# A change to a kernel

A Trainium2 kernel in raw Bass. Each change is traced through the code before it is run; then its result is given, and at the end why.

## The inputs

From the reference program:

~~~python
kernel_name = 'mk_conv_preact_d1_conv_nchw384_9683d1'
_drawn_inputs = setup_inputs
def setup_inputs(seed: int = 0):
    np.random.seed(seed)
    _w = jnp.asarray
    def _rec_inputs():
        import jax
        import jax.numpy as jnp
        _gk = jax.random.key(seed)
        x = -0.0002221 + 1 * jax.random.normal(jax.random.fold_in(_gk, 1), (16, 384, 64, 64), jnp.float32)
        return x
    x = _rec_inputs()
    def _L0_conv_setup():
        import jax, jax.numpy as jnp
        import numpy as np
        DIM = 384
        HEAD_DIM = 32
        NUM_HEADS = DIM // HEAD_DIM
        DOWN = 2
        EPS = 1e-12
        def conv1x1(x, w, b):
            y = jnp.einsum('oc,bchw->bohw', w, x)
            if b is not None:
                y = y + b[None, :, None, None]
            return y
        key = jax.random.key(seed)
        ks = jax.random.split(key, 7)
        s = 1.0 / np.sqrt(DIM)
        x = jax.random.normal(ks[0], (16, DIM, 64, 64), dtype=jnp.float32)
        qk_w = jax.random.normal(ks[1], (2 * DIM, DIM), dtype=jnp.float32) * s
        qk_b = jax.random.normal(ks[2], (2 * DIM,), dtype=jnp.float32) * 0.02
        v_w = jax.random.normal(ks[3], (DIM, DIM), dtype=jnp.float32) * s
        v_b = jax.random.normal(ks[4], (DIM,), dtype=jnp.float32) * 0.02
        proj_w = jax.random.normal(ks[5], (DIM, DIM), dtype=jnp.float32) * s
        proj_b = jax.random.normal(ks[6], (DIM,), dtype=jnp.float32) * 0.02
        temperature = jnp.ones((NUM_HEADS, 1, 1), dtype=jnp.float32)
        return {'x': x, 'qk_w': qk_w, 'qk_b': qk_b, 'v_w': v_w, 'v_b': v_b, 'proj_w': proj_w, 'proj_b': proj_b, 'temperature': temperature}
    _L0_conv_all = _L0_conv_setup()
    _L0_conv_in = {k: v for k, v in _L0_conv_all.items() if k in ('qk_w', 'qk_b', 'v_w', 'v_b', 'proj_w', 'proj_b', 'temperature', )}
    del _L0_conv_all
    return {
        "x": x,
        "L0_conv_qk_w": _L0_conv_in["qk_w"],
        "L0_conv_qk_b": _L0_conv_in["qk_b"],
        "L0_conv_v_w": _L0_conv_in["v_w"],
        "L0_conv_v_b": _L0_conv_in["v_b"],
        "L0_conv_proj_w": _L0_conv_in["proj_w"],
        "L0_conv_proj_b": _L0_conv_in["proj_b"],
        "L0_conv_temperature": _L0_conv_in["temperature"],
    }
def setup_inputs(seed=0):
    import zlib
    import numpy as np
    out = dict(_drawn_inputs(seed))
    spreads = {'L0_conv_temperature': (1.0, 0.6)}
    factors = {'L0_conv_qk_w': 36.521, 'L0_conv_qk_b': 64.0, 'L0_conv_v_b': 22.959}
    for name, (base, spread) in spreads.items():
        noise = np.random.default_rng([zlib.crc32(name.encode()), seed]).standard_normal(out[name].shape)
        drawn = base * np.exp(spread * noise) if base else spread * noise
        out[name] = jnp.asarray(drawn.astype(out[name].dtype))
    for name, factor in factors.items():
        out[name] = (out[name] * factor).astype(out[name].dtype)
    return out
~~~

## The kernel

This version passes the check below. Parts that the changes do not touch are left out, as marked.

~~~python
from contextlib import ExitStack
import concourse.bass as bass
from concourse import mybir
F32 = mybir.dt.float32
F32R = mybir.dt.float32r
I32 = mybir.dt.int32
ALU = mybir.AluOpType
ACT = mybir.ActivationFunctionType
AX = mybir.AxisListType
P = 128
HEAD = 32
POOL = 2
GROUPS = 32
GN_EPS = 1e-5
NORM_EPS = 1e-12
MASKED = -1e30
RSQRT_MAGIC = float(0x5F3759DF)
def conv_attention_program(nc, x, qk_w, qk_b, v_w, v_b, proj_w, proj_b, temperature, out):
    B, C, H, W = x.shape
    NT = C // P
    HW = H * W
    CH = 512
    NCH = HW // CH
    NPOS = HW // (POOL * POOL)
    PCH = NPOS // NCH
    UNITS = NCH * NT
    GP = (C // GROUPS) // NT
    XSLOTS = 2 * NCH
    CG = C + 2
    KQ = 2 * P
    assert PCH == P and NT == 3 and C % GROUPS == 0 and B % 2 == 0 and NCH == 8
    xv = x.rearrange("b (p t) h w -> b p t (h w)", t=NT)
    ov = out.rearrange("b (p t) h w -> b p t (h w)", t=NT)
    POOL_AT = {0: 0, 4: 1, 6: 2, 8: 3, 10: 4, 13: 5, 16: 6, 19: 7}
    SHIFT_AT = 2
    SQUARES_AT = {3: 0, 5: 1, 8: 2, 11: 3, 14: 4, 17: 5, 20: 6, 22: 7}
    TURN_AT = {4: 0, 6: 1, 8: 2, 11: 3, 13: 4, 17: 5, 20: 6, 22: 7}
    GRAM_AT = {6: 0, 8: 1, 10: 2, 13: 3, 15: 4, 19: 5, 22: 6}
    with ExitStack() as ctx:
        def sb(name, shape, dt=F32):
            return ctx.enter_context(nc.sbuf_tensor(name, shape, dt))
        def sem(name):
            return ctx.enter_context(nc.semaphore(name))
        xs = sb("xs", [P, XSLOTS, NT * CH])
        x_hi = sb("x_hi", [P, 2, NT, CH], F32R)
        x_lo = sb("x_lo", [P, 2, NT, CH], F32R)
        staged = sb("staged", [P, 2, NT, CH])
        wT_hi = sb("wT_hi", [P, NT, NT, KQ], F32R)
        wT_lo = sb("wT_lo", [P, NT, NT, KQ], F32R)
        wv_hi = sb("wv_hi", [P, NT, NT, P], F32R)
        wv_lo = sb("wv_lo", [P, NT, NT, P], F32R)
        wpT = sb("wpT", [P, NT, C])
        pooled = sb("pooled", [P, 2, NT * PCH])
        m_hi = sb("m_hi", [P, 2, NT, C], F32R)
        m_lo = sb("m_lo", [P, 2, NT, C], F32R)
        g_hi = sb("g_hi", [P, NT, CG], F32R)
        g_lo = sb("g_lo", [P, NT, CG], F32R)
        xT_hi = sb("xT_hi", [P, 2, CG], F32R)
        xT_lo = sb("xT_lo", [P, 2, CG], F32R)
        t_hi = sb("t_hi", [P, 2, NT, KQ + 4], F32R)
        t_lo = sb("t_lo", [P, 2, NT, KQ + 4], F32R)
        work = sb("work", [P, 3 * C])
        ident = sb("ident", [P, P])
        own_head = sb("own_head", [P, P])
        group_avg = sb("group_avg", [P, P])
        squares = sb("squares", [P, NT * CH], mybir.dt.bfloat16)
        bv_split = sb("bv_split", [P, NT, 2], F32R)
        small = sb("small", [P, 100])
        st = work[:, 0:C].rearrange("p (b e) -> p b e", b=NT)
        key_rows = work[:, C:3 * C].rearrange("p (v b e) -> p v b e", v=2, b=NT)
        query_rows = work[:, C:2 * C].rearrange("p (b e) -> p b e", b=NT)
        gram_raw = work[:, 0:C]
        logits = work[:, 2 * C:3 * C].rearrange("p (b e) -> p b e", b=NT)
        attn = work[:, 0:C].rearrange("p (b e) -> p b e", b=NT)
        m_full = work[:, :].rearrange("p (t o) -> p t o", t=NT)
        cursor = [0]
        def cols(n):
            a = cursor[0]
            cursor[0] += n
            return small[:, a:a + n]
        neg_shift = cols(2)
# ... lines 82 to 114 left out
        main_bank = [ctx.enter_context(nc.psum_tensor(f"main{i}", [P, CH], F32)) for i in range(3)]
        gram_a, gram_b, bank_c, bank_d, bank_f = [
            ctx.enter_context(nc.psum_tensor(n, [P, CH], F32))
# ... lines 118 to 132 left out
        vec_step = sem("vec_step")
# ... lines 134 to 146 left out
        group_done = sem("group_done")
# ... lines 148 to 175 left out
        def wait_count(eng, semaphore, value):
            if isinstance(value, int) and value <= 0:
                return
            eng.wait_ge(semaphore, value)
        class Step:
            def __init__(self, b, parity, half):
                self.b, self.parity, self.half = b, parity, half
        def fixed(b):
            return Step(b, b % 2, b // 2)
        def following(s, n):
            return Step(s.b + n, (s.parity + n) % 2, s.half + (s.parity + n) // 2)
        def pair(i):
            return Step(2 * i + 1, 1, i), Step(2 * i + 2, 0, i + 1)
        def slot(s, j):
            return NCH * s.parity + j
        def gram_parts(g):
            return ((g[:, 0, :], gram_a[:, 0:CG]), (g[:, 1, P:CG], gram_b[:, 0:CG - P]),
                    (g[:, 2, 2 * P:CG], gram_b[:, CG - P:2 * CG - 3 * P]),
                    (g[:, 1, 0:P], bank_d[:, 0:P]), (g[:, 2, 0:2 * P], bank_d[:, P:3 * P]))
# ... lines 195 to 198 left out
        SMALL_LOADS = 4 + 2 + 1 + 1
        WEIGHTS_AFTER = 3
        block = ctx.enter_context(nc.Block())
        @block.sync
        def _(sp):
            def load(s, j):
                sp.dma_start(xs[:, slot(s, j), :].rearrange("p (t n) -> p t n", t=NT),
                             xv[bass.ds(s.b, 1), :, :, j * CH:(j + 1) * CH].rearrange(
                                 "a p t n -> p (a t) n")).then_inc(x_loaded[slot(s, j)], 16)
            def store(s, j):
                sp.wait_ge(evacuated, UNITS * s.b + NT * (j + 1))
                sp.dma_start(ov[bass.ds(s.b, 1), :, :, j * CH:(j + 1) * CH].rearrange(
                    "a p t n -> p (a t) n"), staged[:, j % 2, :, :]).then_inc(out_stored[j % 2], 16)
            def reload(s, j):
                n = following(s, (j + 1) // NCH)
                sp.wait_ge(lo_ready, NCH * s.b + j + 2)
                load(following(n, 2), (j + 1) % NCH)
            def step(s, reloads):
                for j in range(NCH):
                    if j < reloads:
                        reload(s, j)
                    store(s, j)
# ... lines 221 to 259 left out
        def _(pe):
            def three_passes(dst, lhs, rhs, start, stop, skip=False):
                nc.tensor.matmul(dst, lhs[0], rhs[0], start=start, stop=False, skip_group_check=skip)
                nc.tensor.matmul(dst, lhs[0], rhs[1], start=False, stop=False, skip_group_check=skip)
                return nc.tensor.matmul(dst, lhs[1], rhs[0], start=False, stop=stop, skip_group_check=skip)
            def unit(s, u):
# ... lines 266 to 268 left out
                if o == 0:
                    pe.wait_ge(lo_ready, NCH * s.b + j + 1)
                wait_count(pe, evacuated, UNITS * s.b + u - 2)
                for t in range(NT):
                    last = three_passes(
# ... lines 274 to 277 left out
            def shift(s):
                pe.wait_ge(chunk_sum_ready, s.b + 1)
                wait_count(pe, xT_lo_ready, NCH * s.b)
                nc.tensor.matmul(bank_f[:, 0:1], group_avg[:, :], chunk_sum, start=True, stop=True)\
                    .then_inc(shift_done, 1)
            def turn(s, j):
                pe.wait_ge(centred, NCH * s.b + j + 1)
                n = s.b - 1
                if j == 3:
                    wait_count(pe, s_read, NT * n + 2)
                if j == 4:
                    wait_count(pe, s_read, NT * n + 3)
                if j == 5:
                    wait_count(pe, query_rows_ready, n + 1)
                if j == 6:
                    wait_count(pe, p1_lo_ready, NT * n + 3)
                if j == 7:
                    wait_count(pe, m_scaled, NT * n + 3)
                wait_count(pe, xT_lo_ready, NCH * s.b + j)
                for t in range(NT):
                    last = nc.tensor.transpose(bank_f[:, t * P:(t + 1) * P],
                                               pooled[:, j % 2, t * PCH:(t + 1) * PCH], ident[:, :])
                last.then_inc(turned, 1)
            def gram(s, c):
                pe.wait_ge(xT_lo_ready, NCH * s.b + c + 1)
                if c == 0:
                    wait_count(pe, g_lo_ready, s.b)
                h, l = xT_hi[:, c % 2, :], xT_lo[:, c % 2, :]
                first, final = c == 0, c == NCH - 1
                three_passes(gram_a[:, 0:CG], (h[:, 0:P], l[:, 0:P]), (h[:, 0:CG], l[:, 0:CG]), first, final)
                three_passes(gram_b[:, 0:CG - P], (h[:, P:2 * P], l[:, P:2 * P]),
                             (h[:, P:CG], l[:, P:CG]), first, final, skip=True)
                three_passes(gram_b[:, CG - P:2 * CG - 3 * P], (h[:, 2 * P:3 * P], l[:, 2 * P:3 * P]),
                             (h[:, 2 * P:CG], l[:, 2 * P:CG]), False, final, skip=True)\
                    .then_inc(gram_done, 1)
            def intake(s, u):
                if u == SHIFT_AT:
                    shift(s)
                if u in GRAM_AT:
                    gram(s, GRAM_AT[u])
                if u in TURN_AT:
                    turn(s, TURN_AT[u])
            def group_stats(s):
                pe.wait_ge(stats_ready, s.b + 1)
                wait_count(pe, bias_ready, s.b)
                nc.tensor.matmul(bank_c[:, 0:2], group_avg[:, :], mv, start=True, stop=True)\
                    .then_inc(group_done, 1)
            def turn_gram(s):
                pe.wait_ge(gram_raw_ready, s.b + 1)
                wait_count(pe, m_scaled, NT * s.b)
                for k in range(NT):
                    last = nc.tensor.transpose(bank_d[:, k * P:(k + 1) * P], gram_raw[:, k * P:(k + 1) * P],
                                               ident[:, :])
                last.then_inc(gram_turned, 1)
            def t_block(s, blk):
                if blk == 0:
                    pe.wait_ge(g_lo_ready, s.b + 1)
                else:
                    pe.wait_ge(t_lo_ready, NT * s.b + blk)
                for i, dst in enumerate((bank_c[:, 0:KQ], bank_c[:, KQ:2 * KQ], bank_d[:, 0:KQ])):
                    for k in range(NT):
                        last = three_passes(dst, (g_hi[:, k, i * P:(i + 1) * P], g_lo[:, k, i * P:(i + 1) * P]),
                                            (wT_hi[:, k, blk, :], wT_lo[:, k, blk, :]), k == 0, k == NT - 1)
                last.then_inc(t_done, 1)
# ... lines 342 to 347 left out
                    pe.wait_ge(xT_lo_ready, turns)
                buf = blk % 2
                for w0, dst, c0 in ((0, bank_f[:, 0:KQ + 4], 0), (P, bank_f[:, KQ + 4:KQ + 8 + P], P)):
                    for k in range(NT):
                        last = three_passes(dst, (wT_hi[:, k, blk, w0:w0 + P], wT_lo[:, k, blk, w0:w0 + P]),
                                            (t_hi[:, buf, k, c0:KQ + 4], t_lo[:, buf, k, c0:KQ + 4]),
                                            k == 0, k == NT - 1)
                last.then_inc(s_done, 1)
            def turn_scores(s, turns):
                pe.wait_ge(s_scaled, s.b + 1)
                for src, bank in ((st, bank_c), (key_rows[:, 0, :, :], bank_d), (key_rows[:, 1, :, :], bank_f)):
                    if bank is bank_f and turns is not None:
                        pe.wait_ge(xT_lo_ready, turns)
                    for blk in range(NT):
                        last = nc.tensor.transpose(bank[:, blk * P:(blk + 1) * P], src[:, blk, :], ident[:, :])
                last.then_inc(s_turned, 1)
            def fold_proj(s, turns):
                pe.wait_ge(attn_ready, s.b + 1)
                for blk, bank in enumerate((bank_c, bank_d, bank_f)):
                    if bank is bank_f and turns is not None:
                        pe.wait_ge(xT_lo_ready, turns)
                    nc.tensor.matmul(bank[:, 0:C], attn[:, blk, :], wpT[:, blk, :], start=True, stop=True)\
                        .then_inc(p1_done, 1)
            def fold_value(s, turns):
                pe.wait_ge(p1_lo_ready, NT * (s.b + 1))
                for t, bank in enumerate((bank_c, bank_d, bank_f)):
                    if bank is bank_f and turns is not None:
                        pe.wait_ge(xT_lo_ready, turns)
                    for blk in range(NT):
                        last = three_passes(bank[:, 0:C], (wv_hi[:, blk, t, :], wv_lo[:, blk, t, :]),
                                            (g_hi[:, blk, 0:C], g_lo[:, blk, 0:C]), blk == 0, blk == NT - 1)
                    last.then_inc(m_done, 1)
                pe.wait_ge(m_scaled, NT * s.b + 1)
                for o in range(NT):
                    for blk in range(NT):
                        for part, g in enumerate((g_hi, g_lo)):
                            last = nc.tensor.matmul(bank_c[:, 2 * o:2 * o + 2], g[:, blk, o * P:(o + 1) * P],
                                                    bv_split[:, blk, :], start=(blk == 0 and part == 0),
                                                    stop=(blk == NT - 1 and part == 1))
                last.then_inc(bias_done, 1)
            def chain(s, u, with_intake=True):
                def turns(j):
                    return NCH * (s.b + 1) + j + 1 if with_intake else None
                if u == 0:
                    gram(s, NCH - 1)
                if u == 1:
                    group_stats(s)
                if u == 2:
                    turn_gram(s)
                if u == 6:
                    t_block(s, 0)
                if u == 7:
                    t_block(s, 1)
                if u == 9:
                    s_block(s, 0, turns(2))
                    t_block(s, 2)
                if u == 10:
                    s_block(s, 1, turns(2))
                if u == 12:
                    s_block(s, 2, turns(3))
                if u == 15:
                    turn_scores(s, turns(4))
                if u == 18:
                    fold_proj(s, turns(5))
                if u == 21:
                    fold_value(s, turns(6))
            def weights():
                pe.wait_ge(raw_loaded, 16 * 3)
                for n in range(NT * NT):
                    blk, t = divmod(n, NT)
                    if n >= 3:
                        pe.wait_ge(w_lo_ready, n - 2)
                    for half, row in ((0, NT + blk), (1, blk)):
                        last = nc.tensor.transpose(main_bank[n % 3][:, half * P:(half + 1) * P],
                                                   raw_qk[:, row, :].rearrange("p (c t) -> p t c", t=NT)[:, t, :],
                                                   ident[:, :])
                    last.then_inc(w_transposed, 1)
                for blk in range(NT):
                    for t in range(NT):
                        last = nc.tensor.transpose((bank_c, bank_d)[blk % 2][:, t * P:(t + 1) * P],
                                                   raw_p[:, t, blk * P:(blk + 1) * P], ident[:, :])
                    last.then_inc(w_transposed, 1)
                    if blk == 0:
                        pe.wait_ge(w_lo_ready, NT * NT)
                    pe.wait_ge(w_hi_ready, NT * NT + blk)
            pe.wait_ge(consts_ready, 3)
            pe.wait_ge(columns_ready, 2)
            for j in range(NCH):
                if j == 0:
                    shift(fixed(0))
                if j == WEIGHTS_AFTER:
                    weights()
                turn(fixed(0), j)
                if j >= 1:
                    gram(fixed(0), j - 1)
            pe.wait_ge(w_hi_ready, NT * NT + NT)
            for u in range(UNITS):
                intake(fixed(1), u)
                chain(fixed(0), u)
            def step(s, with_chain=True, with_intake=True):
                for u in range(UNITS):
                    if with_intake:
                        intake(following(s, 2), u)
                    if with_chain:
                        chain(following(s, 1), u, with_intake)
                    unit(s, u)
            step(fixed(0))
            with pe.Fori(0, (B - 4) // 2) as i:
                for s in pair(i):
                    step(s)
            step(fixed(B - 3))
            step(fixed(B - 2), with_intake=False)
            step(fixed(B - 1), with_chain=False, with_intake=False)
        @block.scalar
        def _(act):
            def split_hi(s, j):
                act.wait_ge(x_loaded[slot(s, j)], 16 * (s.half + 1))
                if j < 2:
                    act.wait_ge(mean_ready, s.b + 1)
                wait_count(act, unit_done, UNITS * s.b + NT * (j - 1))
                nc.scalar.activation(x_hi[:, j % 2, :, :].rearrange("p t n -> p (t n)"), xs[:, slot(s, j), :],
                                     ACT.Identity, bias=negmean[:, s.parity:s.parity + 1]).then_inc(hi_ready, 1)
            def evacuate(s, u):
                j, o = divmod(u, NT)
                if u == 0:
                    act.wait_ge(bias_ready, s.b + 1)
                if o == 0:
                    wait_count(act, out_stored[j % 2], 16 * ((NCH // 2) * s.b + j // 2))
                act.wait_ge(unit_done, UNITS * s.b + u + 1)
                nc.scalar.activation(staged[:, j % 2, o, :], main_bank[u % 3][:, :], ACT.Identity,
                                     bias=bias[:, NT * s.parity + o:NT * s.parity + o + 1]).then_inc(evacuated, 1)
            def take_squares(s, j):
                act.wait_ge(x_loaded[slot(s, j)], 16 * (s.half + 1))
                if j == 0:
                    act.wait_ge(shift_ready, s.b + 1)
                    wait_count(act, stats_ready, s.b)
                wait_count(act, squares_taken, NCH * s.b + j)
                nc.scalar.activation(squares[:, :], xs[:, slot(s, j), :], ACT.Square,
                                     bias=neg_shift[:, s.parity:s.parity + 1],
                                     accum_out=sum_squares[:, j:j + 1]).then_inc(squares_taken, 1)
            def xT_high(s, j):
                act.wait_ge(turned, NCH * s.b + j + 1)
                wait_count(act, gram_done, NCH * s.b + j - 1)
                nc.scalar.activation(xT_hi[:, j % 2, 0:C], bank_f[:, 0:C], ACT.Copy).then_inc(xT_hi_ready, 1)
            def intake(s, u):
                if u in TURN_AT:
                    xT_high(s, TURN_AT[u])
            def gram_off_diagonal(s):
                act.wait_ge(sums_read, s.b + 1)
                wait_count(act, m_ready, NT * s.b)
                nc.scalar.activation(gram_raw[:, 0:2 * P], gram_a[:, P:3 * P], ACT.Copy)
                nc.scalar.activation(gram_raw[:, 2 * P:3 * P], gram_b[:, P:2 * P], ACT.Copy)\
                    .then_inc(gram_raw_ready, 1)
# ... lines 501 to 513 left out
            def t_high(s, blk):
                act.wait_ge(t_done, NT * s.b + blk + 1)
                if blk == 2:
                    act.wait_ge(s_done, NT * s.b + 1)
                nc.scalar.activation(t_hi[:, blk % 2, 0:2, 0:KQ], bank_c[:, :].rearrange("p (i c) -> p i c", i=2),
                                     ACT.Copy, scale=rstd)
                nc.scalar.activation(t_hi[:, blk % 2, 2, 0:KQ], bank_d[:, 0:KQ], ACT.Copy, scale=rstd)\
                    .then_inc(t_hi_ready, 1)
            def scale_query_rows(s):
                act.wait_ge(s_turned, s.b + 1)
                for blk in range(NT):
                    last = nc.scalar.activation(query_rows[:, blk, :], bank_f[:, blk * P:(blk + 1) * P], ACT.Copy,
                                                scale=eff_bias[:, NT + blk:NT + blk + 1])
                last.then_inc(query_rows_ready, 1)
            def exps(s):
                act.wait_ge(logits_ready, s.b + 1)
                for blk in range(NT):
                    last = nc.scalar.activation(attn[:, blk, :], logits[:, blk, :], ACT.Exp,
                                                bias=neg_max[:, blk:blk + 1], accum_out=exp_sum[:, blk:blk + 1])
                last.then_inc(exp_done, 1)
            def p1_high(s):
                for blk, bank in enumerate((bank_c, bank_d, bank_f)):
                    act.wait_ge(p1_done, NT * s.b + blk + 1)
                    nc.scalar.activation(g_hi[:, blk, 0:C], bank[:, 0:C], ACT.Copy).then_inc(p1_hi_ready, 1)
            def scale_m(s):
                for t, bank in enumerate((bank_c, bank_d, bank_f)):
                    act.wait_ge(m_done, NT * s.b + t + 1)
                    nc.scalar.activation(m_full[:, t, :], bank[:, 0:C], ACT.Copy, scale=rstd).then_inc(m_scaled, 1)
            def m_high(s):
                for t in range(NT):
                    act.wait_ge(m_full_ready, NT * s.b + t + 1)
                    nc.scalar.activation(m_hi[:, s.parity, t, :], m_full[:, t, :], ACT.Copy).then_inc(m_hi_ready, 1)
            def chain(s, u):
                if u == 0:
                    gram_off_diagonal(s)
                if u == 3:
                    gram_high(s)
                if u == 6:
                    t_high(s, 0)
                if u == 7:
                    t_high(s, 1)
                if u == 9:
                    t_high(s, 2)
                if u == 15:
                    scale_query_rows(s)
                if u == 17:
                    exps(s)
                if u == 18:
                    p1_high(s)
                if u == 21:
                    scale_m(s)
                    m_high(s)
            act.dma_start(raw_qk, qk_w.rearrange("(k p) c -> p k c", p=P)).then_inc(raw_loaded, 16)
            act.dma_start(raw_v, v_w.rearrange("(k p) c -> p k c", p=P)).then_inc(raw_loaded, 16)
            act.dma_start(raw_p, proj_w.rearrange("(p t) d -> p t d", t=NT)).then_inc(raw_loaded, 16)
            with nc.allow_non_contiguous_dma(reason="a few hundred single words, once"):
                for hh in range(4):
                    act.dma_start(temp[HEAD * hh:HEAD * (hh + 1), :],
                                 temperature.rearrange("(b h) x y -> h (b x y)", h=4)[hh:hh + 1, :]
                                 .to_broadcast([HEAD, NT])).then_inc(small_loaded, 16)
                for k in range(2):
                    act.dma_start(kq_bias[:, 1 - k, :], qk_b[k * C:(k + 1) * C].rearrange("(b p) -> p b", p=P))\
                        .then_inc(small_loaded, 16)
                act.dma_start(bv, v_b.rearrange("(b p) -> p b", p=P)).then_inc(small_loaded, 16)
                act.dma_start(bp, proj_b.rearrange("(p t) -> p t", t=NT)).then_inc(small_loaded, 16)
            def weights():
                for n in range(NT * NT):
                    blk, t = divmod(n, NT)
                    act.wait_ge(w_transposed, n + 1)
                    nc.scalar.activation(wT_hi[:, t, blk, :], main_bank[n % 3][:, 0:KQ], ACT.Copy)\
                        .then_inc(w_hi_ready, 1)
                for blk in range(NT):
                    act.wait_ge(w_transposed, NT * NT + blk + 1)
                    nc.scalar.activation(wpT[:, blk, :], (bank_c, bank_d)[blk % 2][:, 0:C], ACT.Copy)\
                        .then_inc(w_hi_ready, 1)
                for blk in range(NT):
                    nc.scalar.activation(wv_hi[:, blk, :, :], raw_v[:, blk, :].rearrange("p (c t) -> p t c", t=NT),
                                         ACT.Copy).then_inc(w_hi_ready, 1)
                act.wait_ge(small_loaded, 16 * SMALL_LOADS)
                nc.scalar.activation(bv_split[:, :, 0], bv, ACT.Copy).then_inc(w_hi_ready, 1)
            for j in range(NCH):
                if j == WEIGHTS_AFTER:
                    weights()
                xT_high(fixed(0), j)
                take_squares(fixed(0), j)
            for u in range(UNITS):
                intake(fixed(1), u)
                chain(fixed(0), u)
                if u in SQUARES_AT:
                    take_squares(fixed(1), SQUARES_AT[u])
            split_hi(fixed(0), 0)
            split_hi(fixed(0), 1)
            def step(s, with_chain=True, with_intake=True):
                for u in range(UNITS):
                    if with_intake:
                        intake(following(s, 2), u)
                    if with_chain:
                        chain(following(s, 1), u)
                    evacuate(s, u)
                    j, o = divmod(u, NT)
                    if o == NT - 1:
                        if j + 2 < NCH:
                            split_hi(s, j + 2)
                        elif with_chain:
                            split_hi(following(s, 1), j + 2 - NCH)
                    if with_intake and u in SQUARES_AT:
                        take_squares(following(s, 2), SQUARES_AT[u])
            step(fixed(0))
            with act.Fori(0, (B - 4) // 2) as i:
                for s in pair(i):
                    step(s)
            step(fixed(B - 3))
            step(fixed(B - 2), with_intake=False)
            step(fixed(B - 1), with_chain=False, with_intake=False)
        @block.vector
        def _(dve):
            links = {"base": 0, "count": 0, "setup": 0, "per_image": None}
            def link(ins):
                links["count"] += 1
                ins.then_inc(vec_step, 1)
                dve.wait_ge(vec_step, links["base"] + links["count"])
            def open_links(s):
                links["count"] = 0
                links["base"] = links["setup"] + (0 if links["per_image"] is None else links["per_image"] * s.b)
            def close_links():
                assert links["per_image"] in (None, links["count"])
                links["per_image"] = links["count"]
            def rsqrt(y, v):
                a = newton_a[:, 0:v.shape[1]]
                link(nc.vector.tensor_scalar(a.bitcast(I32), v.bitcast(I32), 1, None, ALU.logical_shift_right))
                link(nc.vector.tensor_scalar(y.bitcast(I32), a.bitcast(I32), -1.0, RSQRT_MAGIC, ALU.mult, ALU.add))
                for _ in range(3):
                    link(nc.vector.scalar_tensor_tensor(out=a, in0=y, scalar=-0.5, in1=v,
                                                        op0=ALU.mult, op1=ALU.mult))
                    link(nc.vector.tensor_tensor(a, a, y, ALU.mult))
                    link(nc.vector.scalar_tensor_tensor(out=y, in0=a, scalar=1.5, in1=y,
                                                        op0=ALU.add, op1=ALU.mult))
            def split_lo(s, j):
                dve.wait_ge(hi_ready, NCH * s.b + j + 1)
                nc.vector.scalar_tensor_tensor(
                    out=x_lo[:, j % 2, :, :].rearrange("p t n -> p (t n)"), in0=xs[:, slot(s, j), :],
                    scalar=negmean[:, s.parity:s.parity + 1],
                    in1=x_hi[:, j % 2, :, :].rearrange("p t n -> p (t n)").bitcast(F32),
                    op0=ALU.add, op1=ALU.subtract).then_inc(lo_ready, 1)
            def take_pool(s, j):
                dst = pooled[:, j % 2, :]
                dve.wait_ge(x_loaded[slot(s, j)], 16 * (s.half + 1))
                wait_count(dve, turned, NCH * s.b + j - 1)
                quads = xs[:, slot(s, j), :].rearrange("p (r a c w) -> p r c a w", a=POOL, w=POOL, c=W // POOL)
                nc.vector.tensor_reduce(dst, quads, AX.XY, ALU.add).then_inc(pool_taken, 1)
                dve.wait_ge(pool_taken, NCH * s.b + j + 1)
                if j == 0:
                    nc.vector.tensor_reduce(chunk_sum, dst, AX.X, ALU.add).then_inc(chunk_sum_ready, 1)
                else:
                    centre(s, j)
            def take_shift(s):
                dve.wait_ge(shift_done, s.b + 1)
                nc.vector.tensor_scalar(neg_shift[:, s.parity:s.parity + 1], bank_f[:, 0:1], -1.0 / (NT * CH), None,
                                        ALU.mult).then_inc(shift_ready, 1)
                dve.wait_ge(shift_ready, s.b + 1)
                centre(s, 0)
            def centre(s, j):
                dst = pooled[:, j % 2, :]
                nc.vector.tensor_scalar(dst, dst, 1.0 / (POOL * POOL), neg_shift[:, s.parity:s.parity + 1],
                                        ALU.mult, ALU.add).then_inc(centred, 1)
            def xT_low(s, j):
                dve.wait_ge(xT_hi_ready, NCH * s.b + j + 1)
                nc.vector.tensor_tensor(xT_lo[:, j % 2, 0:C], bank_f[:, 0:C], xT_hi[:, j % 2, 0:C].bitcast(F32),
                                        ALU.subtract).then_inc(xT_lo_ready, 1)
            def intake(s, u):
                if u == SHIFT_AT + 1:
                    take_shift(s)
                if u in TURN_AT:
                    xT_low(s, TURN_AT[u])
            def partition_stats(s):
                dve.wait_ge(gram_done, NCH * (s.b + 1))
                link(nc.vector.tensor_reduce(two_sums, gram_b[:, KQ:KQ + P + 3:P + 2], AX.X, ALU.add))
                nc.vector.scalar_tensor_tensor(out=all_sums, in0=gram_a[:, C:C + 1], scalar=1.0, in1=two_sums,
                                               op0=ALU.mult, op1=ALU.add).then_inc(sums_read, 1)
                dve.wait_ge(squares_taken, NCH * (s.b + 1))
                link(nc.vector.tensor_reduce(all_squares, sum_squares, AX.X, ALU.add))
                dve.wait_ge(sums_read, s.b + 1)
                link(nc.vector.tensor_scalar(mv[:, 0:1], all_sums, 1.0 / (NT * NPOS), None, ALU.mult))
                nc.vector.tensor_scalar(mv[:, 1:2], all_squares, 1.0 / (NT * HW), None, ALU.mult)\
                    .then_inc(stats_ready, 1)
            def group_scale(s):
                dve.wait_ge(group_done, s.b + 1)
                link(nc.vector.tensor_copy(gmv, bank_c[:, 0:2]))
                link(nc.vector.tensor_tensor(mean2, gmv[:, 0:1], gmv[:, 0:1], ALU.mult))
                link(nc.vector.scalar_tensor_tensor(out=var, in0=gmv[:, 1:2], scalar=GN_EPS, in1=mean2,
                                                    op0=ALU.add, op1=ALU.subtract))
                rsqrt(rstd, var)
                link(nc.vector.tensor_tensor(negmean[:, s.parity:s.parity + 1],
                                             neg_shift[:, s.parity:s.parity + 1], gmv[:, 0:1], ALU.subtract))
                nc.vector.tensor_tensor(delta, gmv[:, 0:1], rstd, ALU.mult).then_inc(mean_ready, 1)
            def gram_low(s):
                dve.wait_ge(g_hi_ready, s.b + 1)
                for (dst, src), (high, _) in zip(gram_parts(g_lo), gram_parts(g_hi)):
                    last = nc.vector.scalar_tensor_tensor(out=dst, in0=src, scalar=rstd, in1=high.bitcast(F32),
                                                          op0=ALU.mult, op1=ALU.subtract)
                last.then_inc(g_lo_ready, 1)
                dve.wait_ge(g_lo_ready, s.b + 1)
                dve.wait_ge(t_cols_hi, s.b + 1)
                dve.wait_ge(mean_ready, s.b + 1)
                for buf in range(2):
                    nc.vector.tensor_copy(t_lo[:, buf, :, KQ:KQ + 2], g_lo[:, :, C:CG])
                    last = nc.vector.tensor_tensor(t_lo[:, buf, :, KQ + 2:KQ + 4],
                                                   delta.unsqueeze(2).to_broadcast([P, NT, 2]),
                                                   t_hi[:, buf, :, KQ + 2:KQ + 4].bitcast(F32), ALU.subtract)
                last.then_inc(t_cols_lo, 1)
            def t_low(s, blk):
                dve.wait_ge(t_hi_ready, NT * s.b + blk + 1)
                nc.vector.scalar_tensor_tensor(out=t_lo[:, blk % 2, 0:2, 0:KQ],
                                               in0=bank_c[:, :].rearrange("p (i c) -> p i c", i=2), scalar=rstd,
                                               in1=t_hi[:, blk % 2, 0:2, 0:KQ].bitcast(F32),
                                               op0=ALU.mult, op1=ALU.subtract)
                nc.vector.scalar_tensor_tensor(out=t_lo[:, blk % 2, 2, 0:KQ], in0=bank_d[:, 0:KQ], scalar=rstd,
                                               in1=t_hi[:, blk % 2, 2, 0:KQ].bitcast(F32),
                                               op0=ALU.mult, op1=ALU.subtract).then_inc(t_lo_ready, 1)
            def read_scores(s, blk):
                dve.wait_ge(s_done, NT * s.b + blk + 1)
                ws = w_sums.rearrange("p (v s b) -> p v s b", v=2, s=2)
                nc.vector.tensor_copy(ws[:, :, 0, blk], bank_f[:, KQ:KQ + 4:2])
                nc.vector.tensor_copy(ws[:, :, 1, blk], bank_f[:, KQ + 4 + P:KQ + 8 + P:2])
                nc.vector.tensor_copy(st[:, blk, :], bank_f[:, P:2 * P])
                nc.vector.scalar_tensor_tensor(out=key_rows[:, 0, blk, :], in0=bank_f[:, 0:P], scalar=1.0,
                                               in1=ident[:, :], op0=ALU.mult, op1=ALU.mult,
                                               accum_out=norm2[:, blk:blk + 1])
                nc.vector.scalar_tensor_tensor(out=key_rows[:, 1, blk, :], in0=bank_f[:, KQ + 4:KQ + 4 + P],
                                               scalar=1.0, in1=ident[:, :], op0=ALU.mult, op1=ALU.mult,
                                               accum_out=norm2[:, NT + blk:NT + blk + 1]).then_inc(s_read, 1)
            def scale_scores(s):
                dve.wait_ge(s_read, NT * (s.b + 1))
                w_s, w_delta = w_sums[:, 0:2 * NT], w_sums[:, 2 * NT:4 * NT]
                link(nc.vector.tensor_tensor(eff_bias, kq_bias_flat, w_delta, ALU.subtract))
                link(nc.vector.tensor_scalar(n_eff_bias, eff_bias, float(NPOS), None, ALU.mult))
                link(nc.vector.scalar_tensor_tensor(out=norm_b, in0=w_s, scalar=2.0, in1=n_eff_bias,
                                                    op0=ALU.mult, op1=ALU.add))
                link(nc.vector.tensor_tensor(norm_b, norm_b, eff_bias, ALU.mult))
                link(nc.vector.tensor_tensor(norm_b, norm_b, norm2, ALU.add))
                link(nc.vector.tensor_scalar(norm_b, norm_b, NORM_EPS * NORM_EPS, None, ALU.max))
                rsqrt(rnorm, norm_b)
                nc.vector.tensor_tensor(key_cols[:, 0:NT], rnorm[:, 0:NT], eff_bias[:, 0:NT], ALU.mult)
                link(nc.vector.tensor_tensor(key_cols[:, NT:2 * NT], rnorm[:, 0:NT], w_s[:, 0:NT], ALU.mult))
                nc.vector.tensor_tensor(sum_q, w_s[:, NT:2 * NT], n_eff_bias[:, NT:2 * NT], ALU.add)
                nc.vector.tensor_tensor(rq_temp, rnorm[:, NT:2 * NT], temp, ALU.mult)
                nc.vector.tensor_tensor(st, st, rnorm[:, 0:NT].unsqueeze(2).to_broadcast([P, NT, P]), ALU.mult)
                nc.vector.tensor_copy(work[:, C:3 * C].rearrange("p (k e) -> p k e", e=P),
                                      key_cols.unsqueeze(2).to_broadcast([P, 2 * NT, P])).then_inc(s_scaled, 1)
            def make_logits(s):
                dve.wait_ge(s_turned, s.b + 1)
                dve.wait_ge(s_scaled, s.b + 1)
                v = [bank[:, 0:C].rearrange("p (b e) -> p b e", b=NT) for bank in (bank_c, bank_d)]
                link(nc.vector.tensor_tensor(st, v[1], sum_q.unsqueeze(2).to_broadcast([P, NT, P]), ALU.mult))
                link(nc.vector.tensor_tensor(st, v[0], st, ALU.add))
                dve.wait_ge(query_rows_ready, s.b + 1)
                link(nc.vector.tensor_tensor(st, st, query_rows, ALU.add))
                for blk in range(NT):
                    last = nc.vector.scalar_tensor_tensor(out=logits[:, blk, :], in0=st[:, blk, :],
                                                          scalar=rq_temp[:, blk:blk + 1], in1=own_head[:, :],
                                                          op0=ALU.mult, op1=ALU.add)
                link(last)
                nc.vector.tensor_reduce(neg_max, logits, AX.X, ALU.max, negate=True).then_inc(logits_ready, 1)
            def normalise_attn(s):
                dve.wait_ge(exp_done, s.b + 1)
                link(nc.vector.reciprocal(exp_sum, exp_sum))
                nc.vector.tensor_tensor(attn, attn, exp_sum.unsqueeze(2).to_broadcast([P, NT, P]), ALU.mult)\
                    .then_inc(attn_ready, 1)
            def p1_low(s):
                for blk, bank in enumerate((bank_c, bank_d, bank_f)):
                    dve.wait_ge(p1_hi_ready, NT * s.b + blk + 1)
                    nc.vector.tensor_tensor(g_lo[:, blk, 0:C], bank[:, 0:C], g_hi[:, blk, 0:C].bitcast(F32),
                                            ALU.subtract).then_inc(p1_lo_ready, 1)
            def add_identity(s):
                for t in range(NT):
                    dve.wait_ge(m_scaled, NT * s.b + t + 1)
                    d = m_full[:, t, t * P:(t + 1) * P]
                    nc.vector.tensor_tensor(d, d, ident[:, :], ALU.add).then_inc(m_full_ready, 1)
            def m_low(s):
                for t in range(NT):
                    dve.wait_ge(m_hi_ready, NT * s.b + t + 1)
                    nc.vector.tensor_tensor(m_lo[:, s.parity, t, :], m_full[:, t, :],
                                            m_hi[:, s.parity, t, :].bitcast(F32), ALU.subtract).then_inc(m_ready, 1)
            def make_bias(s):
                dve.wait_ge(bias_done, s.b + 1)
                link(nc.vector.tensor_reduce(bias_raw, bank_c[:, 0:2 * NT].rearrange("p (o h) -> p o h", h=2),
                                             AX.X, ALU.add))
                nc.vector.scalar_tensor_tensor(out=bias[:, NT * s.parity:NT * (s.parity + 1)], in0=bias_raw,
                                               scalar=negmean[:, s.parity:s.parity + 1], in1=bp,
                                               op0=ALU.subtract, op1=ALU.add)\
                    .then_inc(bias_ready, 1)
            def chain(s, u):
                if u == 0:
                    open_links(s)
                    partition_stats(s)
                if u == 1:
                    group_scale(s)
                if u == 3:
                    gram_low(s)
                if u == 6:
                    t_low(s, 0)
                if u == 7:
                    t_low(s, 1)
                if u == 9:
                    t_low(s, 2)
                    read_scores(s, 0)
                if u == 10:
                    read_scores(s, 1)
                if u == 12:
                    read_scores(s, 2)
                    scale_scores(s)
                if u == 15:
                    make_logits(s)
                if u == 17:
                    normalise_attn(s)
                if u == 18:
                    p1_low(s)
                if u == 21:
                    add_identity(s)
                    m_low(s)
                    make_bias(s)
                    close_links()
            def weights():
                for n in range(NT * NT):
                    blk, t = divmod(n, NT)
                    dve.wait_ge(w_hi_ready, n + 1)
                    nc.vector.tensor_tensor(wT_lo[:, t, blk, :], main_bank[n % 3][:, 0:KQ],
                                            wT_hi[:, t, blk, :].bitcast(F32), ALU.subtract).then_inc(w_lo_ready, 1)
                for blk in range(NT):
                    dve.wait_ge(w_hi_ready, NT * NT + NT + blk + 1)
                    nc.vector.tensor_tensor(wv_lo[:, blk, :, :], raw_v[:, blk, :].rearrange("p (c t) -> p t c", t=NT),
                                            wv_hi[:, blk, :, :].bitcast(F32), ALU.subtract).then_inc(w_lo_ready, 1)
                dve.wait_ge(w_hi_ready, NT * NT + 2 * NT + 1)
                nc.vector.tensor_tensor(bv_split[:, :, 1], bv, bv_split[:, :, 0].bitcast(F32), ALU.subtract)\
                    .then_inc(w_lo_ready, 1)
                dve.wait_ge(small_loaded, 16 * SMALL_LOADS)
            nc.vector.memset(xT_hi[:, :, C:CG].bitcast(F32), 1.0).then_inc(columns_ready, 1)
            nc.vector.memset(xT_lo[:, :, C:CG].bitcast(F32), 0.0).then_inc(columns_ready, 1)
            take_pool(fixed(0), 0)
            take_shift(fixed(0))
            for j in range(NCH):
                if j == WEIGHTS_AFTER:
                    weights()
                if j + 1 < NCH:
                    take_pool(fixed(0), j + 1)
                xT_low(fixed(0), j)
            dve.wait_ge(consts_ready, 3)
            for u in range(UNITS):
                intake(fixed(1), u)
                chain(fixed(0), u)
                if u in POOL_AT:
                    take_pool(fixed(1), POOL_AT[u])
            split_lo(fixed(0), 0)
            split_lo(fixed(0), 1)
            def step(s, with_chain=True, with_intake=True):
                for u in range(UNITS):
                    j, o = divmod(u, NT)
                    if with_intake:
                        intake(following(s, 2), u)
                    if with_chain:
                        chain(following(s, 1), u)
                    if with_intake and u in POOL_AT:
                        take_pool(following(s, 2), POOL_AT[u])
                    if o == NT - 1:
                        if j + 2 < NCH:
                            split_lo(s, j + 2)
                        elif with_chain:
                            split_lo(following(s, 1), j + 2 - NCH)
            step(fixed(0))
            with dve.Fori(0, (B - 4) // 2) as i:
                for s in pair(i):
                    step(s)
            step(fixed(B - 3))
            step(fixed(B - 2), with_intake=False)
            step(fixed(B - 1), with_chain=False, with_intake=False)
_INS = ["x", "L0_conv_qk_w", "L0_conv_qk_b", "L0_conv_v_w", "L0_conv_v_b", "L0_conv_proj_w", "L0_conv_proj_b",
        "L0_conv_temperature"]
def kernel(**inputs):
    import numpy as np
    import concourse.bacc as bacc
    from concourse import mybir as mb
    from concourse.bass_utils import run_bass_kernel_spmd as run
    nc = bacc.Bacc("TRN2", target_bir_lowering=False, num_devices=1, dynamic_dma_scratch_size=256)
    arrays, args = {}, []
    for name in _INS:
        a = np.ascontiguousarray(inputs[name])
        arrays[name] = a
        args.append(nc.dram_tensor(name, a.shape, mb.dt.from_np(a.dtype), kind="ExternalInput").ap())
    y = nc.dram_tensor("y", inputs["x"].shape, mb.dt.float32, kind="ExternalOutput").ap()
    conv_attention_program(nc, *args, y)
    r = run(nc, [arrays], core_ids=[0])
    return r.results[0]["y"]
~~~

## The check

Each version is built for the chip and then run in the instruction-level simulator with its race detector on. The run must end, and the outputs must be finite and agree with the reference within bounds. A version can fail by a data race, a semaphore race, a deadlock, NaN or inf, wrong values, a read of memory that it has not written, or a refusal by the build. The simulator fills memory that was never written with NaN and refuses most reads of bytes that still belong to an earlier tile. The race detector takes semaphore waits and drains, with what follows from them, as order. Queue order serves between TensorE's matmuls and transposes, except in the row-tile case below; on another engine it does not order a compute instruction's write after an earlier compute instruction's read, whatever the distance. It also counts as data races, when nothing orders them, two engines on one PSUM bank and 32-partition quadrant, reads included; two matmuls from different row tiles of one tiling mode into one bank and quadrant; and two Pool instructions in which different Q7 cores both read or both write the same 16 partitions, the cores being counted from each operand's start partition. A wait on an engine's compute instruction covers its earlier compute instructions. Most reads of SBUF or PSUM bytes last written under another tensor's name are refused, padding included.

## Change 1, to the kernel above

~~~diff
--- before.py
+++ after.py
@@ -31,11 +31,11 @@
     assert PCH == P and NT == 3 and C % GROUPS == 0 and B % 2 == 0 and NCH == 8
     xv = x.rearrange("b (p t) h w -> b p t (h w)", t=NT)
     ov = out.rearrange("b (p t) h w -> b p t (h w)", t=NT)
-    POOL_AT = {0: 0, 4: 1, 6: 2, 8: 3, 10: 4, 13: 5, 16: 6, 19: 7}
+    POOL_AT = {0: 0, 4: 1, 6: 2, 8: 3, 10: 4, 13: 5, 17: 6, 19: 7}
     SHIFT_AT = 2
     SQUARES_AT = {3: 0, 5: 1, 8: 2, 11: 3, 14: 4, 17: 5, 20: 6, 22: 7}
     TURN_AT = {4: 0, 6: 1, 8: 2, 11: 3, 13: 4, 17: 5, 20: 6, 22: 7}
-    GRAM_AT = {6: 0, 8: 1, 10: 2, 13: 3, 15: 4, 19: 5, 22: 6}
+    GRAM_AT = {7: 0, 8: 1, 10: 2, 13: 3, 16: 4, 19: 5, 22: 6, 23: 7}
     with ExitStack() as ctx:
         def sb(name, shape, dt=F32):
             return ctx.enter_context(nc.sbuf_tensor(name, shape, dt))
@@ -388,8 +388,6 @@
             def chain(s, u, with_intake=True):
                 def turns(j):
                     return NCH * (s.b + 1) + j + 1 if with_intake else None
-                if u == 0:
-                    gram(s, NCH - 1)
                 if u == 1:
                     group_stats(s)
                 if u == 2:
@@ -440,6 +438,7 @@
                 turn(fixed(0), j)
                 if j >= 1:
                     gram(fixed(0), j - 1)
+            gram(fixed(0), NCH - 1)
             pe.wait_ge(w_hi_ready, NT * NT + NT)
             for u in range(UNITS):
                 intake(fixed(1), u)
@@ -556,7 +555,7 @@
                     t_high(s, 2)
                 if u == 15:
                     scale_query_rows(s)
-                if u == 17:
+                if u == 16:
                     exps(s)
                 if u == 18:
                     p1_high(s)
@@ -681,10 +680,13 @@
                 nc.vector.tensor_tensor(xT_lo[:, j % 2, 0:C], bank_f[:, 0:C], xT_hi[:, j % 2, 0:C].bitcast(F32),
                                         ALU.subtract).then_inc(xT_lo_ready, 1)
             def intake(s, u):
-                if u == SHIFT_AT + 1:
+                if u == SHIFT_AT:
                     take_shift(s)
                 if u in TURN_AT:
                     xT_low(s, TURN_AT[u])
+                if u == UNITS - 1:
+                    open_links(s)
+                    partition_stats(s)
             def partition_stats(s):
                 dve.wait_ge(gram_done, NCH * (s.b + 1))
                 link(nc.vector.tensor_reduce(two_sums, gram_b[:, KQ:KQ + P + 3:P + 2], AX.X, ALU.add))
@@ -803,9 +805,6 @@
                                                op0=ALU.subtract, op1=ALU.add)\
                     .then_inc(bias_ready, 1)
             def chain(s, u):
-                if u == 0:
-                    open_links(s)
-                    partition_stats(s)
                 if u == 1:
                     group_scale(s)
                 if u == 3:
@@ -824,7 +823,7 @@
                     scale_scores(s)
                 if u == 15:
                     make_logits(s)
-                if u == 17:
+                if u == 16:
                     normalise_attn(s)
                 if u == 18:
                     p1_low(s)
@@ -858,6 +857,8 @@
                     take_pool(fixed(0), j + 1)
                 xT_low(fixed(0), j)
             dve.wait_ge(consts_ready, 3)
+            open_links(fixed(0))
+            partition_stats(fixed(0))
             for u in range(UNITS):
                 intake(fixed(1), u)
                 chain(fixed(0), u)
~~~

### Trace

1. Diff, in order.
 - `POOL_AT`: pool 6 moves from unit 16 to 17 (`pooled`, `pool_taken`, `centred`).
 - `GRAM_AT`: gram 0 moves 6→7, gram 4 moves 15→16, and gram 7 is added at 23 (`gram_a`, `gram_b`, `xT_hi/lo`, `gram_done`).
 - PE `chain`: `gram(s, NCH - 1)` at u=0 is removed; the prologue gains `gram(fixed(0), NCH - 1)`.
 - ACT `exps` and DVE `normalise_attn` move 17→16 (`attn`, `exp_sum`, `exp_done`, `attn_ready`).
 - DVE `intake`: `take_shift` moves from unit 3 to 2. `open_links` and `partition_stats` are added at u=23 (`vec_step`, `links`, `mv`, `sums_read`, `stats_ready`).
 - DVE `chain`: the same two calls leave u=0; the prologue gains them for image 0.

2. Pool 6. `take_pool` waits `turned >= 8b+5`, so turn 4 (unit 13) has read `pooled[:,0]`. Pool 6 at 17 is still before turn 6 at 20, which waits `centred`. Closed by those two waits.

3. Gram placement. Gram 0 at unit 7 waits `xT_lo_ready >= 8b+1`, set by turn 0 at unit 4. ACT's `xT_high` for j=2 (unit 8) waits `gram_done >= 8b+1`, now supplied at unit 7. j=6 (unit 20) needs `8b+5`, and gram 4 is at 16. At unit 22 `intake` issues gram 6, then turn 7; gram 7 at 23 waits `xT_lo_ready >= 8b+8`. No count is supplied later than its reader needs. The final flag still falls on c=7, since `final = c == NCH - 1`.

4. Are gram banks overwritten early? Gram 0 of image b waits `g_lo_ready >= b`, so image b-1's last printed reader, `gram_low`, has finished with them. The body of `gram_high` is left out, but `g_hi_ready` precedes `gram_low`. Closed as far as printed.

5. Does `partition_stats` at unit 23 deadlock? It waits `gram_done >= 8(b+1)` and `squares_taken >= 8(b+1)`. PE issues gram 7 at unit 23 before `unit(s, 23)`; ACT takes squares 7 at unit 22. The `split_lo` for j=7 comes at u=17, and split 0 of the next image at u=20, so PE's units 21 and 22 lack nothing from DVE's unit 23. No cycle.

6. `take_shift` at 2: PE `shift` is in its unit 2 `intake`, waiting `chunk_sum_ready`, issued by DVE at unit 0. DVE waits `shift_done`, and PE's path there (`group_stats` at unit 1, `stats_ready` from earlier) needs nothing later from DVE. Closed.

7. `exps` at 16: ACT waits `logits_ready` from DVE unit 15; DVE `normalise_attn` waits `exp_done`; PE's `fold_proj` waits `attn_ready` at 18. PE's unit 15 `turn_scores` precedes them. Closed.

8. Is `mv` overwritten under a reader? Image n's `group_stats` reads it; DVE waited `group_done` in `group_scale` of image n, many units before unit 23. Closed.

9. Do the link counts survive the move? `link` waits on `links["base"] + links["count"]`, and `open_links` sets `base = setup + per_image * s.b`. `close_links` is at chain unit 21, before `open_links` at 23, so the count assertion still compares whole images: 3 links from `partition_stats` plus the rest. In the prologue image 0 opens with base 0, closes at 21, and image 1 opens at 23 with base L, L being `per_image`. The count is sound.

10. Does each `link` then get the right base inside the runtime loop? `with dve.Fori(0, (B - 4) // 2) as i:` emits its Python body once, with `i` a runtime value; `links` is a Python dictionary read when the instruction is built. B=16 gives i = 0..5.
 - Before the loop, `step(fixed(0))` at unit 23 calls `open_links` for image 2: base = 2L, a plain integer.
 - Loop body, first step, s.b = 2i+1: the chain is for image 2i+2. Its `chain` no longer calls `open_links`, so units 1 to 21 are emitted with base 2L as a constant.
 - At its unit 23, `open_links` for image 2i+3 sets a base in i; the second step's chain is image 2i+3 and uses it, correctly.
 - The second step's unit 23 sets base for image 2i+4, but the next trip does not re-emit the first step.

11. Numbers. Trip i=0: image 2, constant 2L is right. Trip i=1: image 4 needs base 4L. The wait after `tensor_copy(gmv, ...)` should be `4L+4`, but the instruction holds `2L+4`. By then `vec_step` stands at 4L+3 or more (images 0 to 3 whole, plus image 4's three links), so the wait passes at once. The same is true of every link of that image, on trips 1 to 5.

12. What does a passed wait leave unordered? `link(nc.vector.tensor_copy(gmv, bank_c[:, 0:2]))` is followed directly by `tensor_tensor(mean2, gmv[:, 0:1], gmv[:, 0:1], ALU.mult)`, on the same engine. No other wait stands between them: `group_done` is before the copy, and `mean_ready` is only issued at the end. The Trainium skill's VectorE page says the drain does not make a same-engine read-after-write safe without a semaphore. So the read of `gmv` and the write of it are unordered. `rsqrt`, `scale_scores` and `make_logits` follow in the same way.

13. After the loop, `step(fixed(B - 3))` chains image 14 with the base expression left by the loop, in terms of `i`. Correct is 14L; with i=5 it is 14L, with i=6 it would be 16L and the wait could never be met. Which value, or whether the builder accepts it, the printed lines do not show. This comes after trip 1 in the run, and could come first only as a build refusal.

14. Weighing. The schedule moves of steps 2 to 8 close. The certain fault is step 10: the first image of each pair from trip 1 on waits on image 2's link counts, so dependent DVE instructions run unordered, first at `gmv` in image 4. The stale loop expression is a less certain second, as a refusal or a hang. The forecast is a data race among DVE instructions on the small statistics columns.

Verdict before the run: it fails with a data race (chance of passing: 4 in 100).

### Result

The version failed with a data race.

~~~text
RaceCondition: Single-core race (core 0)
READ(small) without proper synchronization with prior op WRITE(small) which is DVE instruction #555, but this READ is only synchronized with DVE instructions through #553.
Prior Instruction I-6256 : DVE TensorCopy wait:S[group_done]>=R[DVE_tmp_6243] out=[dt.float32@small_set+16:[[100, 128], [1, 2]]] in=[dt.float32@bank_c_set:[[512, 128], [1, 2]]]  update:S[vec_step]++1
Current Instruction I-6258 : DVE TensorTensor wait:S[vec_step]>=88 out=[dt.float32@small_set+18:[[100, 128], [1, 1]]] in=[dt.float32@small_set+16:[[100, 128], [1, 1]], dt.float32@small_set+16:[[100, 128], [1, 1]]] op=AluOpType.mult  update:S[vec_step]++1
~~~

## Trying a fix

Steps 10 to 12 found this fault: instruction I-6258 reads `gmv` after `vec_step>=88`, which is 2L+4 with L=42, covering DVE only through #553, while the copy is #555. The chain must take its base again from its own image, keeping the count of 3.

~~~diff
--- before.py
+++ after.py
@@ -634,4 +634,6 @@
             def open_links(s):
                 links["count"] = 0
+                rebase_links(s)
+            def rebase_links(s):
                 links["base"] = links["setup"] + (0 if links["per_image"] is None else links["per_image"] * s.b)
             def close_links():
@@ -806,4 +808,6 @@
                     .then_inc(bias_ready, 1)
             def chain(s, u):
+                if u == 0:
+                    rebase_links(s)
                 if u == 1:
                     group_scale(s)
~~~

Each chain now computes `base` from its own `s.b` inside the emitted trip, and after the loop image 14 gets the integer 14L, so the expression of step 13 is replaced too. The count stays 3 across the step boundary and closes at 42. The remaining risk is a race that this one hid, through an alias in the left-out column layout or the earlier gram 7. The printed waits appear to cover the moves, so a pass is likely. Chance of passing: 88 in 100.

The patched version passed the check.

The pass confirms the base as the fault and shows that no second fault is reported behind it; the patched version was not run on a chip. The wait for 88 is not what covers DVE through #553: by itself it reaches only as far as image 2's copy into `gmv`. The order through #553 comes from the later wait on `pool_taken` in `take_pool` at unit 0, after which stand only the `chunk_sum` reduction and the copy, #555. The patch cures: unit 0 recomputes `base` from that chain's `s.b` and keeps the count of 3. It adds no wait and gives up no part of the change. The call at unit 23 still serves the links of `partition_stats`.

## Why change 1 failed

The Trainium skill's VectorE page decides the case: the drain does not make a same-engine read-after-write safe, so a chip could read stale `gmv` (not run). A wait for a count that earlier links already supplied does not order the copy that comes after those links. Before the change, `open_links(s)` at unit 0 of `chain` set the base in the same emitted step as the links that used it.

The trace in hindsight. Steps 10 to 12 decided it, with the right cause. Step 11 is false in "The same is true of every link of that image": the 3 links of `partition_stats` for image 4 are built at unit 23 of the loop's second step with the right base, so 39 of the 42 are wrong. Step 13's doubt about the base left over after the loop is settled only in part by these results: the version was built and ran, so the builder accepts it, but which value it takes is not shown; the patched version does not have it for image 14's chain, since unit 0 recomputes the base from the integer `s.b`. Step 4 rested in part on `gram_high`, which is left out.

To carry over. When a call that sets a Python-held semaphore base moves across a step boundary around a runtime loop, check which base each wait in the once-emitted body was built with, and whether that base is right on every trip and after the loop.
